# A change to a kernel

A Trainium2 kernel in raw Bass. Each change is traced through the code before it is run; then its result is given, and at the end why.

## The inputs

From the reference program:

~~~python
kernel_name = 'mk_cond_resid_d4_seqx_r4_4c448d'
~~~

The reference program's inputs, by name, type and shape:

~~~text
x: float32 [4, 512, 256]
itok_B_0_8: int32 [4]
itok_B_0_7: int32 [4]
itok_B_0_2: int32 [4]
L0_cond_W1: float32 [10, 256, 64]
L0_cond_b1: float32 [10, 64]
L0_cond_W2: float32 [10, 64, 256]
L0_cond_b2: float32 [10, 256]
L0_cond_gamma: float32 [10, 256]
L0_cond_beta: float32 [10, 256]
L1_cond_weight: float32 [8, 256, 256]
L1_cond_bias: float32 [8, 256]
L2_cond_expert_wi: float32 [4, 256, 1024]
L2_cond_expert_wo: float32 [4, 1024, 256]
L2_cond_share_wi: float32 [3, 256, 1024]
L2_cond_share_wo: float32 [3, 1024, 256]
L2_cond_gate_vecs: float32 [3, 4]
L2_cond_gate_w1: float32 [1024, 256]
L2_cond_gate_w2: float32 [256, 4]
L3_cond_W1: float32 [256, 64]
L3_cond_b1: float32 [64]
L3_cond_v: float32 [64]
~~~

## The kernel

This version passes the check below. Parts that the changes do not touch are left out, as marked.

~~~python
from contextlib import ExitStack
import concourse.bass as bass
from concourse import mybir
ALU = mybir.AluOpType
ACT = mybir.ActivationFunctionType
AX = mybir.AxisListType
F32 = mybir.dt.float32
F32R = mybir.dt.float32r
BF16 = mybir.dt.bfloat16
I32 = mybir.dt.int32
P = 128
NEG = -1e30
LN_EPS = 1e-5
GATE_TEMP = 0.1
class Steps:
    def __init__(self, sem, names, first=0):
        self.sem, self.names, self.first = sem, names.split(), first
    def at(self, i, name):
        return i * len(self.names) + (self.names.index(name) + 1 - self.first * len(self.names))
# ... lines 20 to 25 left out
):
    B, S, D = x.shape
    KD = D // P
    R = S // P
    A = L0_W1.shape[2]
# ... lines 31 to 40 left out
    NT = L2_gate_vecs.shape[0]
    NE = L2_gate_vecs.shape[1]
    assert PAIRS % RING == 0 and HALVES % 2 == 0 and HP == 2
    A_SLOT = dict(xT=22, hid=24, subj_w=25, adapt=26, stats=27, xb=28, norm=28, normT=30, x1_hi=31, x1_lo=33, y=34, base=37)
    GATE_PART = 38
    C_SLOT = dict(gate=1, logits=2, gates=3, comb=3, x3_split=5, rows=6, val=8, att=8, scores=10, prefix=11, suffix=12,
                  max=13, arg=14, exp=14, prob_hi=15, prob_lo=15, out=20)
# ... lines 48 to 54 stand in the diff
        def psum(name, shape):
            return ctx.enter_context(nc.psum_tensor(name, shape, F32))
        def sem(name):
            return ctx.enter_context(nc.semaphore(name))
        ident = sb("ident", [P, P])
        ones = sb("ones", [P, P])
        rel_sign = sb("rel_sign", [P, R, S], BF16)
        jcol_i = sb("jcol_i", [P, R], I32)
        jcol = sb("jcol", [P, 2, R])
        zeros = sb("zeros", [P, S], BF16)
        half_pow = sb("half_pow", [P, R])
        type_bc_i = sb("type_bc_i", [P, B], I32)
# ... lines 67 to 87 left out
        w1_hi = sb("w1_hi", [P, KD, A], F32R)
        w1_lo = sb("w1_lo", [P, KD, A], F32R)
        w2 = sb("w2", [A + 1, D])
        w2_hi = sb("w2_hi", [A + 1, D], F32R)
        w2_lo = sb("w2_lo", [A + 1, D], F32R)
        b1 = sb("b1", [A, 1])
        gamma = sb("gamma", [P, KD])
        beta = sb("beta", [P, KD])
        subj_w = sb("subj_w", [P, KD, D])
        subj_wT_hi = sb("subj_wT_hi", [P, KD, D], F32R)
        subj_wT_lo = sb("subj_wT_lo", [P, KD, D], F32R)
        subj_b = sb("subj_b", [P, KD])
        xbT = sb("xbT", [P, KD, S])
# ... lines 101 to 111 left out
        opT_hi = sb("opT_hi", [P, KD, S], F32R)
        opT_lo = sb("opT_lo", [P, KD, S], F32R)
# ... lines 114 to 143 left out
        prob = sb("prob", [P, R, S])
# ... lines 145 to 152 left out
        ps_net = psum("ps_net", [P, 2, KD, S])
        ps_side = psum("ps_side", [P, 2, S])
        types_in, small_in, gate_in = sem("types_in"), sem("small_in"), sem("gate_in")
        x0_in = [sem("x0_in0"), sem("x0_in1")]
        x_in, w1_in, a_in, subj_in, out_stored = sem("x_in"), sem("w1_in"), sem("a_in"), sem("subj_in"), sem("out_stored")
        raw_in = [sem("raw_in0"), sem("raw_in1")]
        zeros_ready, const_ready, const_step, rel_ready, att_w_ready = (
            sem("zeros_ready"), sem("const_ready"), sem("const_step"), sem("rel_ready"), sem("att_w_ready"))
        par_step, par_exp_done, par_l2_ready = sem("par_step"), sem("par_exp_done"), sem("par_l2_ready")
        x2_hi_ready, x2_lo_ready = sem("x2_hi_ready"), sem("x2_lo_ready")
        w_hi_ready, w_lo_ready = sem("w_hi_ready"), sem("w_lo_ready")
        hid_done, hid_hi_ready, hid_lo_ready = sem("hid_done"), sem("hid_hi_ready"), sem("hid_lo_ready")
        net_chunk_done = sem("net_chunk_done")
        evac_act, evac_dve, base_ready = sem("evac_act"), sem("evac_dve"), sem("base_ready")
        a_pe = Steps(sem("a_pe"), "xT0 xT1 hid subj_wT adapt0 adapt1 normT0 normT1 y0 y1", 1)
        a_act = Steps(sem("a_act"), "xhi0 xhi1 hid subj_w_hi x1hi0 x1hi1", 1)
# ... lines 169 to 179 stand in the diff
                                    "val_hi val_lo prefix suffix max1 max2 max3 "
                                    "arg0 arg1 arg2 phi0 plo0 phi1 phi2 plo2 phi3 plo3 "
                                    "den0 rden0 out0 out1 den1 rden1 out2 out3")
        c_pool = Steps(sem("c_pool"), "arg3 plo1")
        e_pe = Steps(sem("e_pe"), "gate_h logits rows0 att0 rows1 att1 score_row score_col out0 out1 out2 out3")
        e_act = Steps(sem("e_act"), "last0 gate_exp gated0 gated1 gated2 x3hi0 x3hi1 att0 rows0 att1 rows1 val_hi score_col max0 exp0 exp1 exp2 exp3 late0 late1 late2 late3")
        e_dve = Steps(sem("e_dve"), "par mask gate_h gate_max gate_rec gates comb0 comb1 comb2 comb3 last1 ones x3lo0 x3lo1 "
# ... lines 187 to 189 left out
        e_pool = Steps(sem("e_pool"), "comb0 comb1 comb2 val_lo arg3 plo1 late0 late1 late2 late3")
        block = ctx.enter_context(nc.Block())
        def f32(ap):
            return ap.bitcast(F32)
        def c_steps(i, final):
            return (e_pe, e_act, e_dve, e_pool, 0) if final else (c_pe, c_act, c_dve, c_pool, i)
        def score_banks(final):
            return (ps_net[:, 1, 0], ps_net[:, 1, 1]) if final else (ps_side[:, 1], ps_side[:, 0])
# ... lines 198 to 201 left out
        def rows_half(h):
            return slice(h * HS, (h + 1) * HS)
# ... lines 204 to 220 left out
        def _(sp):
# ... lines 222 to 224 left out
            def load_params(i):
# ... lines 226 to 228 left out
                with nc.allow_non_contiguous_dma(reason="a few vectors, one element to a partition"):
                    sp.dma_start(w1[:], L0_W1[la].rearrange("o (k p) a -> p (o k) a", p=P)).then_inc(w1_in, 16)
                    sp.dma_start(b1[:], L0_b1[la].rearrange("o a -> a o")).then_inc(w1_in, 16)
                    sp.dma_start(w2[0:A], L0_W2[la].rearrange("o a d -> (o a) d")).then_inc(a_in, 16)
                    sp.dma_start(w2[A:A + 1], L0_b2[la]).then_inc(a_in, 16)
                    sp.dma_start(gamma[:], L0_gamma[la].rearrange("o (k p) -> p (o k)", p=P)).then_inc(a_in, 16)
                    sp.dma_start(beta[:], L0_beta[la].rearrange("o (k p) -> p (o k)", p=P)).then_inc(a_in, 16)
                    sp.dma_start(subj_w[:], L1_weight[su].rearrange("o (k p) d -> p (o k) d", p=P)).then_inc(subj_in, 16)
                    sp.dma_start(subj_b[:], L1_bias[su].rearrange("o (k p) -> p (o k)", p=P)).then_inc(subj_in, 16)
# ... lines 238 to 257 left out
            def batch(b, first, last):
                kind = sp.value_load(type_row[0:1, bass.ds(b, 1)], min_val=0, max_val=NT - 1)
                for h in range(HALVES):
                    if not (first and h == 0):
                        load_half(b, h, kind)
                    if h == 4 and not last:
                        if first:
                            sp.wait_ge(p_dve.sem, p_dve.at(0, "x2T1"))
                        else:
                            sp.wait_ge(a_dve.sem, a_dve.at(b, "x2T1"))
# ... lines 268 to 272 left out
            for h in range(2):
                rows = slice(h * R // 2, (h + 1) * R // 2)
                sp.dma_start(x_rows[:, rows], x[0:1, rows_half(h)].rearrange("o (r p) d -> p (o r) d", p=P)).then_inc(x0_in[h], 16)
# ... lines 276 to 287 left out
        def _(pe):
# ... lines 289 to 306 left out
            def transpose_subj(bank):
                for k in range(KD):
                    for o in range(KD):
                        c = k * D + o * P
                        last = nc.tensor.transpose(bank[:, c:c + P], subj_w[:, o, k * P:(k + 1) * P], ident[:])
                return last
# ... lines 313 to 318 left out
            def stage_a(slot, i, after_c):
# ... lines 320 to 328 left out
                if slot == A_SLOT["subj_w"]:
                    pe.wait_ge(subj_in, 32 * (i + 1))
                    pe.wait_ge(a_dve.sem, a_dve.at(i, "xlo1"))
                    transpose_subj(ps_side[:, 1]).then_inc(a_pe.sem, 1)
                if slot == A_SLOT["hid"]:
                    pe.wait_ge(a_act.sem, a_act.at(i, "xhi1"))
                    pe.wait_ge(a_dve.sem, a_dve.at(i, "xlo0"))
                    pe.wait_ge(a_pool.sem, a_pool.at(i, "w1_lo"))
                    product(ps_side[0:A, 0], [(w1_hi[:, k], w1_lo[:, k], opT_hi[:, k], opT_lo[:, k]) for k in range(KD)],
                            (a_dve.sem, a_dve.at(i, "xlo1"))).then_inc(a_pe.sem, 1)
                if slot == A_SLOT["adapt"]:
                    for t in range(2):
                        if t == 0:
                            pe.wait_ge(a_pool.sem, a_pool.at(i, "w2_lo"))
                            pe.wait_ge(a_dve.sem, a_dve.at(i, "hid_lo"))
                        else:
                            pe.wait_ge(a_dve.sem, a_dve.at(i, "subj_w_lo"))
                        adapt_half(ps_side[:, t], t).then_inc(a_pe.sem, 1)
                if 0 <= slot - A_SLOT["normT"] < KD:
                    k = slot - A_SLOT["normT"]
                    pe.wait_ge(a_dve.sem, a_dve.at(i, "norm"))
                    for r in range(R):
                        last = nc.tensor.transpose(ps_side[:, k, r * P:(r + 1) * P], norm[:, r, k * P:(k + 1) * P], ident[:])
                    last.then_inc(a_pe.sem, 1)
                if 0 <= slot - A_SLOT["y"] < KD:
                    o = slot - A_SLOT["y"]
                    pe.wait_ge(a_act.sem, a_act.at(i, "x1hi0"))
                    product(ps_side[:, o], [(subj_wT_hi[:, k, o * P:(o + 1) * P], subj_wT_lo[:, k, o * P:(o + 1) * P],
                                             opT_hi[:, k], opT_lo[:, k]) for k in range(KD)],
                            (a_dve.sem, a_dve.at(i, "x1lo1")), (a_act.sem, a_act.at(i, "x1hi1"))).then_inc(a_pe.sem, 1)
            def prologue():
                warm = ps_net[:, 1, 1]
                pe.wait_ge(zeros_ready, 1)
                keep_warm(WARM_XT, warm)
                pe.wait_ge(const_ready, 2)
                for h in range(2):
                    pe.wait_ge(x0_in[h], 16)
                    transpose_half(ps_side[:, h], x_rows, h).then_inc(p_pe.sem, 1)
                keep_warm(WARM_HID, warm)
                for h in range(2):
                    rows = rows_half(h)
                    pe.wait_ge(p_act.sem, p_act.at(0, f"xhi{h}"))
# ... lines 371 to 383 stand in the diff
                    transpose_half(ps_side[:, h], norm, h).then_inc(p_pe.sem, 1)
                keep_warm(WARM_Y, warm)
# ... lines 386 to 392 stand in the diff
                                       [(subj_wT_hi[:, k, cols], subj_wT_lo[:, k, cols], opT_hi[:, k, rows], opT_lo[:, k, rows]) for k in range(KD)],
                                       (p_dve.sem, p_dve.at(0, f"x1lo{h}")))
                    last.then_inc(p_pe.sem, 1)
            def keep_warm(n, bank):
                for _ in range(n):
                    mm(bank, zeros[:, 0:P], zeros[:], start=True, stop=True)
            def nets_in_sbuf(i, nets):
                pe.wait_ge(evac_act, NG * i + nets)
                pe.wait_ge(evac_dve, NG * i + nets)
            def gate_terms(first_net, end_net):
                if first_net == 0:
                    pe.wait_ge(gate_in, 32)
                for o in range(KD):
                    for c in range(first_net * KD, end_net * KD):
                        last = mm(ps_side[:, 0, o:o + 1], gate_w1[:, c, o * P:(o + 1) * P], netT[:, c // KD, c % KD, 0:1],
                                  start=(o == 0 and c == 0), stop=(c == NG * KD - 1), skip_group_check=True)
                return last
            def gate_logits():
                for o in range(KD):
                    last = mm(ps_side[:, 1, 0:NG], gate_h[:, o], gate_w2[:, o], start=(o == 0), stop=(o == KD - 1))
                return last
            def transpose_rows(t):
                for r in (2 * t, 2 * t + 1):
                    for k in range(KD):
                        c = (r % 2) * D + k * P
                        last = nc.tensor.transpose(ps_side[:, t, c:c + P], x3T[:, k, r * P:(r + 1) * P], ident[:])
# ... lines 419 to 561 left out
            def batch(b, first, last):
                for q in range(SLOTS):
# ... lines 564 to 568 left out
                    if q == (END_GATE_PART if last else GATE_PART):
                        if not last:
                            pe.wait_ge(a_dve.sem, a_dve.at(b + 1, "x2T0"))
# ... lines 572 to 592 left out
        def _(act):
            fn = nc.scalar.activation
            def stage_a(slot, i, after_c):
                if 0 <= slot - A_SLOT["xT"] < KD:
# ... lines 597 to 600 left out
                    fn(opT_hi[:, k], ps_side[:, k], ACT.Copy).then_inc(a_act.sem, 1)
                if slot == A_SLOT["hid"]:
                    act.wait_ge(a_pe.sem, a_pe.at(i, "hid"))
                    fn(hT[:], ps_side[0:A, 0], ACT.Relu, bias=b1[:]).then_inc(a_act.sem, 1)
                if slot == A_SLOT["subj_w"]:
                    act.wait_ge(a_pe.sem, a_pe.at(i, "subj_wT"))
                    fn(subj_wT_hi[:].rearrange("p k d -> p (k d)"), ps_side[:, 1], ACT.Copy).then_inc(a_act.sem, 1)
                if 0 <= slot - A_SLOT["x1_hi"] < KD:
                    k = slot - A_SLOT["x1_hi"]
                    act.wait_ge(a_dve.sem, a_dve.at(i, f"x1T{k}"))
                    fn(opT_hi[:, k], x1T[:, k], ACT.Copy).then_inc(a_act.sem, 1)
            def stage_c(slot, i):
                if slot == C_SLOT["logits"]:
                    act.wait_ge(c_dve.sem, c_dve.at(i, "gate_max"))
                    fn(gate_e[:], ps_side[:, 1, 0:NG], ACT.Exp, bias=neg_gmax[:], accum_out=gate_sum[:]).then_inc(c_act.sem, 1)
                if slot == C_SLOT["x3_split"]:
                    for k in range(KD):
                        act.wait_ge(c_dve.sem, c_dve.at(i, f"comb{k}3"))
                        fn(opT_hi[:, k], x3T[:, k], ACT.Copy).then_inc(c_act.sem, 1)
# ... lines 620 to 623 left out
                if slot == C_SLOT["att"]:
                    act.wait_ge(c_pe.sem, c_pe.at(i, "att"))
                    fn(attT[:], ps_side[0:A, 0], ACT.Tanh, bias=att_b[:]).then_inc(c_act.sem, 1)
                attention(slot, i, False)
            def attention(slot, i, final):
                pe_s, act_s, dve_s, pool_s, n = c_steps(i, final)
                if slot == C_SLOT["scores"]:
                    act.wait_ge(pe_s.sem, pe_s.at(n, "score_col"))
                    fn(score_col[:], score_banks(final)[1][:, 0:R], ACT.Copy).then_inc(act_s.sem, 1)
                if slot == C_SLOT["suffix"]:
                    act.wait_ge(dve_s.sem, dve_s.at(n, "prefix"))
                    fn(max_row[:], prefix_max[:, 1:S + 1], ACT.Identity, bias=c_buffers(final)[0][:, 3:4]).then_inc(act_s.sem, 1)
                if 0 <= slot - C_SLOT["exp"] < R:
# ... lines 637 to 640 left out
                    fn(prob[:, l], prob[:, l], ACT.Exp, bias=score_col[:, l:l + 1]).then_inc(act_s.sem, 1)
            def copy_rows(t, dst):
                return fn(dst[:, 2 * t:2 * t + 2].rearrange("p r d -> p (r d)"), ps_side[:, t], ACT.Copy)
            def last_gates(slot):
                if slot == END_GATE - 1:
                    act.wait_ge(net_chunk_done, (B - 1) * SLOTS + HALF0_END + 1)
                    fn(netT[:, NG - 1, :, 0:HS], ps_net[:, (NETS - 1) % 2, 0].rearrange("p (k s) -> p k s", k=KD), ACT.Copy).then_inc(e_act.sem, 1)
                if slot == END_GATE:
                    act.wait_ge(e_dve.sem, e_dve.at(0, "gate_max"))
                    fn(gate_e[:], ps_side[:, 1, 0:NG], ACT.Exp, bias=neg_gmax[:], accum_out=gate_sum[:]).then_inc(e_act.sem, 1)
                if slot == END_GATE + 1:
                    act.wait_ge(e_dve.sem, e_dve.at(0, "gates"))
                    for n in range(NG - 1):
                        half = netT[:, n, :, rows_half(1)]
                        fn(half, half, ACT.Copy, scale=gates[:, n:n + 1]).then_inc(e_act.sem, 1)
            def last_rows():
                _, x3_end, vh, _ = c_buffers(True)
                for h in range(2):
                    act.wait_ge(e_dve.sem, e_dve.at(0, "last1" if h else "comb3"))
                    fn(opT_hi[:, :, rows_half(h)], x3T[:, :, rows_half(h)], ACT.Copy).then_inc(e_act.sem, 1)
                for h in range(2):
                    act.wait_ge(e_pe.sem, e_pe.at(0, f"att{h}"))
                    fn(attT[:, rows_half(h)], ps_hid[0:A, h, 0:HS], ACT.Tanh, bias=att_b[:]).then_inc(e_act.sem, 1)
# ... lines 664 to 666 left out
                fn(vh[:, :, 0:D], x3_end[:], ACT.Copy).then_inc(e_act.sem, 1)
            def split_weights(b, p, free):
                w, half = p % RING, p // HP
                act.wait_ge(raw_in[half % 2], 32 * ((HALVES // 2) * b + half // 2 + 1))
                if free:
                    act.wait_ge(net_chunk_done, b * SLOTS + 2 * (p - RING) + 2)
                c = slice((p % HP) * 2 * P, (p % HP + 1) * 2 * P)
                fn(wi_hi[:, w], raw_wi[:, half % 2, :, c], ACT.Copy)
                fn(wo_hi[:, w], raw_wo[:, half % 2, 2 * (p % HP):2 * (p % HP) + 2], ACT.Copy).then_inc(w_hi_ready, 1)
            def split_x2(b):
                for k in range(KD):
                    act.wait_ge(a_dve.sem, a_dve.at(b, f"x2T{k}"))
                    fn(x2T_hi[:, k], next_x2T[:, k], ACT.Copy).then_inc(x2_hi_ready, 1)
            def evacuate(b, net):
# ... lines 681 to 688 left out
                if net >= 2:
                    fn(netT[:, net - 1, 0], ps_net[:, net % 2, 0], ACT.Copy).then_inc(evac_act, 1)
            def batch(b, first, last):
                for q in range(SLOTS):
# ... lines 693 to 695 left out
                    fn(hid_hi[:, q % 2], ps_hid[:, q % 2], ACT.Relu).then_inc(hid_hi_ready, 1)
                    if first and q == 0:
                        act.wait_ge(par_step, 2)
                        fn(gate_prob[:], gate_prob[:], ACT.Exp, scale=1.0 / GATE_TEMP).then_inc(par_exp_done, 1)
                    p = pair_to_split(q, last)
                    if p is not None and p < PAIRS:
                        split_weights(b, p, not (first and p < RING))
                    elif p is not None:
                        split_weights(b + 1, p - PAIRS, True)
# ... lines 705 to 716 left out
            def halves(bank):
                return bank.rearrange("p (k s) -> p k s", k=KD)
            kind = act.value_load(type_id.rearrange("(o b) -> o b", o=1)[0:1, 0:1], min_val=0, max_val=NT - 1)
            for h in range(2):
                act.wait_ge(p_pe.sem, p_pe.at(0, f"xT{h}"))
                fn(opT_hi[:, :, rows_half(h)], halves(ps_side[:, h]), ACT.Copy).then_inc(p_act.sem, 1)
            e, cols = bass.ds(kind, 1), slice(0, F // 2)
            act.dma_start(raw_wi[:, 0], L2_expert_wi[e, :, cols].rearrange("o (k p) f -> p (o k) f", p=P)).then_inc(raw_in[0], 16)
            act.dma_start(raw_wo[:, 0], L2_expert_wo[e, cols].rearrange("o (c p) d -> p (o c) d", p=P)).then_inc(raw_in[0], 16)
# ... lines 726 to 733 stand in the diff
            with nc.allow_non_contiguous_dma(reason="two vectors, one element to a partition"):
                act.dma_start(att_b[:], L3_b1.rearrange("(a o) -> a o", o=1)).then_inc(small_in, 16)
                act.dma_start(att_v[:], L3_v.rearrange("(a o) -> a o", o=1)).then_inc(small_in, 16)
            act.dma_start(att_w[:], L3_W1.rearrange("(k p) a -> p k a", p=P)).then_inc(small_in, 16)
# ... lines 738 to 747 stand in the diff
            split_weights(0, 2, False)
            batch(0, True, False)
            with act.Fori(1, B - 1) as b:
                batch(b, False, False)
            batch(B - 1, False, True)
            last_rows()
            for q in range(SLOTS):
                attention(q, B - 1, True)
            for t in range(R):
                act.wait_ge(e_dve.sem, e_dve.at(0, "late_rden"))
                fn(norm[:, t], out_bank(t, "late")[:, 0:D], ACT.Copy, scale=rden_late[:, t:t + 1]).then_inc(e_act.sem, 1)
        @block.vector
        def _(dve):
            v = nc.vector
            def stage_a(slot, i):
                def here(name):
                    dve.wait_ge(a_dve.sem, a_dve.at(i, name))
                if slot == A_SLOT["xT"]:
                    dve.wait_ge(w1_in, 32 * (i + 1))
                    v.tensor_copy(w1_hi[:], w1[:]).then_inc(a_dve.sem, 1)
                if 0 <= slot - A_SLOT["xT"] < KD:
                    k = slot - A_SLOT["xT"]
                    dve.wait_ge(a_act.sem, a_act.at(i, f"xhi{k}"))
                    v.tensor_tensor(opT_lo[:, k], ps_side[:, k], f32(opT_hi[:, k]), ALU.subtract).then_inc(a_dve.sem, 1)
                if slot == A_SLOT["xT"] + 1:
                    dve.wait_ge(a_in, 64 * (i + 1))
                    v.tensor_copy(w2_hi[:], w2[:]).then_inc(a_dve.sem, 1)
                if slot == A_SLOT["hid"]:
# ... lines 776 to 778 left out
                    v.tensor_tensor(hT_lo[0:A], hT[:], f32(hT_hi[0:A]), ALU.subtract).then_inc(a_dve.sem, 1)
                if slot == A_SLOT["subj_w"]:
                    dve.wait_ge(a_act.sem, a_act.at(i, "subj_w_hi"))
                    v.tensor_tensor(subj_wT_lo[:].rearrange("p k d -> p (k d)"), ps_side[:, 1],
                                    f32(subj_wT_hi[:].rearrange("p k d -> p (k d)")), ALU.subtract).then_inc(a_dve.sem, 1)
                if slot == A_SLOT["adapt"]:
                    for t in range(2):
                        dve.wait_ge(a_pe.sem, a_pe.at(i, f"adapt{t}"))
                        rows = slice(2 * t, 2 * t + 2)
                        v.tensor_tensor(norm[:, rows].rearrange("p r d -> p (r d)"), ps_side[:, t],
                                        x_rows[:, rows].rearrange("p r d -> p (r d)"), ALU.add).then_inc(a_dve.sem, 1)
                if slot == A_SLOT["stats"]:
                    here("sum1")
                    norm_steps(slice(0, R), here, lambda ins: ins.then_inc(a_dve.sem, 1))
                if slot == A_SLOT["xb"]:
                    here("xlo1")
                    for k in range(KD):
                        v.scalar_tensor_tensor(out=xbT[:, k], in0=f32(opT_hi[:, k]), scalar=beta[:, k:k + 1], in1=f32(opT_lo[:, k]),
                                               op0=ALU.add, op1=ALU.add).then_inc(a_dve.sem, 1)
                if slot == A_SLOT["norm"]:
                    dve.wait_ge(a_pool.sem, a_pool.at(i, "rstd"))
                    for r in range(R):
                        last = v.tensor_scalar(norm[:, r], norm[:, r], mean[:, r:r + 1], rstd[:, r:r + 1], ALU.subtract, ALU.mult)
                    last.then_inc(a_dve.sem, 1)
                if 0 <= slot - A_SLOT["normT"] < KD:
                    k = slot - A_SLOT["normT"]
                    dve.wait_ge(a_pe.sem, a_pe.at(i, f"normT{k}"))
                    here(f"xb{k}")
                    v.scalar_tensor_tensor(out=x1T[:, k], in0=ps_side[:, k], scalar=gamma[:, k:k + 1], in1=xbT[:, k],
                                           op0=ALU.mult, op1=ALU.add).then_inc(a_dve.sem, 1)
                if slot == A_SLOT["x1_lo"]:
                    here("x1T1")
                    for k in range(KD):
                        dve.wait_ge(a_act.sem, a_act.at(i, f"x1hi{k}"))
                        v.tensor_tensor(opT_lo[:, k], x1T[:, k], f32(opT_hi[:, k]), ALU.subtract).then_inc(a_dve.sem, 1)
                if 0 <= slot - A_SLOT["y"] < KD:
                    k = slot - A_SLOT["y"]
                    dve.wait_ge(a_pe.sem, a_pe.at(i, f"y{k}"))
                    v.scalar_tensor_tensor(out=next_x2T[:, k], in0=ps_side[:, k], scalar=subj_b[:, k:k + 1], in1=x1T[:, k],
                                           op0=ALU.add, op1=ALU.add).then_inc(a_dve.sem, 1)
            def make_mask(i, final):
                _, _, dve_s, _, n = c_steps(i, final)
# ... lines 821 to 827 stand in the diff
                if part == 0:
                    dve.wait_ge(pe_s.sem, pe_s.at(n, "gate_h"))
                    for o in range(KD):
                        last = v.tensor_scalar(gate_h[:, o], ones[:], ps_side[:, 0, o:o + 1], 0.0, ALU.mult, ALU.max)
                    last.then_inc(dve_s.sem, 1)
                if part == 1:
                    dve.wait_ge(pe_s.sem, pe_s.at(n, "logits"))
                    v.tensor_reduce(neg_gmax[:], ps_side[:, 1, 0:NG], AX.X, ALU.max, negate=True).then_inc(dve_s.sem, 1)
                if part == 2:
# ... lines 837 to 839 left out
                    v.tensor_scalar(gates[:], gate_e[:], gate_rec[:, 0:1], None, ALU.mult).then_inc(dve_s.sem, 1)
                    dve.wait_ge(dve_s.sem, dve_s.at(n, "gates"))
                    dve.wait_ge(base_ready, i + 1)
            def last_gates(slot):
# ... lines 844 to 850 left out
                for n in {END_GATE: (0,), END_GATE + 1: (1, 2), END_GATE + 2: (3,)}.get(slot, ()):
# ... lines 852 to 854 left out
                    v.scalar_tensor_tensor(out=half, in0=netT[:, n, :, rows_half(0)], scalar=gates[:, n:n + 1], in1=half,
                                           op0=ALU.mult, op1=ALU.add).then_inc(e_dve.sem, 1)
            def last_rows():
# ... lines 858 to 860 left out
                v.scalar_tensor_tensor(out=half, in0=ps_net[:, (NETS - 1) % 2, 1].rearrange("p (k s) -> p k s", k=KD),
                                       scalar=gates[:, NG - 1:NG], in1=half, op0=ALU.mult, op1=ALU.add).then_inc(e_dve.sem, 1)
# ... lines 863 to 865 left out
                for h in range(2):
                    dve.wait_ge(e_act.sem, e_act.at(0, f"x3hi{h}"))
                    v.tensor_tensor(opT_lo[:, :, rows_half(h)], x3T[:, :, rows_half(h)], f32(opT_hi[:, :, rows_half(h)]), ALU.subtract).then_inc(e_dve.sem, 1)
            def stage_c(slot, i):
                def here(name):
                    dve.wait_ge(c_dve.sem, c_dve.at(i, name))
# ... lines 872 to 878 left out
                if 0 <= slot - C_SLOT["comb"] < 2:
                    for n in (2 * (slot - C_SLOT["comb"]), 2 * (slot - C_SLOT["comb"]) + 1):
                        for k in range(KD):
                            if n > 0:
                                here(f"comb{k}{n - 1}")
                            v.scalar_tensor_tensor(out=x3T[:, k], in0=netT[:, n, k], scalar=gates[:, n:n + 1], in1=x3T[:, k],
                                                   op0=ALU.mult, op1=ALU.add).then_inc(c_dve.sem, 1)
                if slot == C_SLOT["x3_split"]:
                    for k in range(KD):
                        dve.wait_ge(c_act.sem, c_act.at(i, f"x3hi{k}"))
                        v.tensor_tensor(opT_lo[:, k], x3T[:, k], f32(opT_hi[:, k]), ALU.subtract).then_inc(c_dve.sem, 1)
                if slot == C_SLOT["val"]:
# ... lines 891 to 893 left out
                    v.tensor_tensor(val_lo[:, :, 0:D], x3_rows[:], f32(val_hi[:, :, 0:D]), ALU.subtract).then_inc(c_dve.sem, 1)
                attention(slot, i, False)
            def attention(slot, i, final):
# ... lines 897 to 899 left out
                def here(name):
                    dve.wait_ge(dve_s.sem, dve_s.at(m, name))
# ... lines 902 to 906 left out
                if slot == C_SLOT["max"]:
                    dve.wait_ge(act_s.sem, act_s.at(m, "max0"))
                    for n, (side, c) in enumerate([(prefix_max[:, 0:S], 5), (suffix_max[:, 0:S], 4), (suffix_max[:, 1:S + 1], 5)]):
                        here(f"max{n}" if n else "suffix")
                        v.scalar_tensor_tensor(out=max_row[:], in0=side, scalar=par_c[:, c:c + 1], in1=max_row[:],
                                               op0=ALU.add, op1=ALU.max).then_inc(dve_s.sem, 1)
                if slot == C_SLOT["arg"]:
                    here("max3")
                    for l in range(R - 1):
                        v.tensor_tensor(prob[:, l], mask[:, l], max_row[:], ALU.subtract).then_inc(dve_s.sem, 1)
                if 0 <= slot - C_SLOT["prob_hi"] < R:
# ... lines 918 to 921 left out
                    v.tensor_copy(prob_hi[:, l], prob[:, l]).then_inc(dve_s.sem, 1)
                    if l != 1:
                        here(f"phi{l}")
                        v.tensor_tensor(prob_lo[:, l], prob[:, l], f32(prob_hi[:, l]), ALU.subtract).then_inc(dve_s.sem, 1)
# ... lines 926 to 931 left out
            def output(n, i, mode):
# ... lines 933 to 942 left out
                for t in tiles:
                    v.scalar_tensor_tensor(out=out_rows[:, t], in0=out_bank(t, mode)[:, 0:D], scalar=rden[:, t:t + 1], in1=x3_c[:, t],
                                           op0=ALU.mult, op1=ALU.add).then_inc(dve_s.sem, 1)
            step = [0]
            def link(ins):
                step[0] += 1
                ins.then_inc(par_step, 1)
                dve.wait_ge(par_step, step[0])
            def parameters(slot):
# ... lines 952 to 958 left out
                if slot == 1:
# ... lines 960 to 962 left out
                    for t in range(NT):
                        ins = v.tensor_scalar(gate_prob[:, t * NE:(t + 1) * NE], gate_prob[:, t * NE:(t + 1) * NE],
                                              gv_sum[:, t:t + 1], None, ALU.mult)
                    link(ins)
                if slot == 2:
                    dve.wait_ge(types_in, 16)
                    link(v.tensor_copy(type_bc[:], type_bc_i[:]))
                    for t in range(NT):
                        ins = v.tensor_scalar(onehot[:, :, t], type_bc[:], float(t), None, ALU.is_equal)
                    link(ins)
                if slot == 3:
                    for e in range(2):
                        diag = gate_prob[:, e:e + (NT - 1) * (NE + 1) + 1:NE + 1]
                        for t in range(NT):
                            ins = v.tensor_scalar(pick[:, :, t], onehot[:, :, t], diag[:, t:t + 1], None, ALU.mult)
                        link(ins)
                        link(v.tensor_reduce(par_v[:, :, e:e + 1], pick[:], AX.X, ALU.add))
                if slot == 4:
                    v.tensor_tensor(par_v[:, :, 2], onehot[:, :, 1], onehot[:, :, 0], ALU.subtract)
                    for t in range(NT):
                        ins = v.tensor_scalar(par_v[:, :, 3 + t], onehot[:, :, t], -NEG, NEG, ALU.mult, ALU.add)
                    link(ins)
                if slot in (5, 6):
                    dve.wait_ge(rel_ready, 1)
                    for r in (2 * (slot - 5), 2 * (slot - 5) + 1):
                        cnt = par_v[:, :, 6 + r]
# ... lines 989 to 994 stand in the diff
                done(last)
                here("stats")
                v.tensor_tensor(mean[:, rows], stats[:, rows, 1], stats[:, rows, 4], ALU.add)
                v.tensor_tensor(mean_gap[:, rows], stats[:, rows, 1], stats[:, rows, 4], ALU.subtract)
                done(v.tensor_tensor(var_eps[:, rows], stats[:, rows, 2], stats[:, rows, 5], ALU.add))
                here("sums")
                v.tensor_scalar(mean[:, rows], mean[:, rows], 0.5, None, ALU.mult)
                v.scalar_tensor_tensor(out=mean_gap[:, rows], in0=mean_gap[:, rows], scalar=0.25, in1=mean_gap[:, rows], op0=ALU.mult, op1=ALU.mult)
                done(v.tensor_scalar(var_eps[:, rows], var_eps[:, rows], 1.0 / D, LN_EPS, ALU.mult, ALU.add))
                here("mean")
                done(v.tensor_tensor(var_eps[:, rows], var_eps[:, rows], mean_gap[:, rows], ALU.add))
            def prologue():
                def here(name):
                    dve.wait_ge(p_dve.sem, p_dve.at(0, name))
                def done(ins):
                    ins.then_inc(p_dve.sem, 1)
                def halves(bank):
                    return bank.rearrange("p (k s) -> p k s", k=KD)
                def add_x(h):
                    dve.wait_ge(p_pe.sem, p_pe.at(0, f"adapt{h}"))
                    t = slice(2 * h, 2 * h + 2)
                    done(v.tensor_tensor(norm[:, t].rearrange("p r d -> p (r d)"), ps_net[:, 0, h], x_rows[:, t].rearrange("p r d -> p (r d)"), ALU.add))
                    here(f"sum{h}")
                def statistics(h):
                    norm_steps(slice(2 * h, 2 * h + 2), lambda name: here(f"{name}{h}"), done)
                def normalise(h):
                    dve.wait_ge(p_pool.sem, p_pool.at(0, f"rstd{h}"))
# ... lines 1022 to 1035 stand in the diff
                    done(last)
                def x1_lo(h):
                    rows = rows_half(h)
                    dve.wait_ge(p_act.sem, p_act.at(0, f"x1hi{h}"))
                    done(v.tensor_tensor(opT_lo[:, :, rows], x1T[:, :, rows], f32(opT_hi[:, :, rows]), ALU.subtract))
                def add_y(h):
                    dve.wait_ge(p_pe.sem, p_pe.at(0, f"y{h}"))
                    for k in range(KD):
                        last = v.scalar_tensor_tensor(out=next_x2T[:, k, rows_half(h)], in0=halves(ps_hid[:, h])[:, k], scalar=subj_b[:, k:k + 1],
                                                      in1=x1T[:, k, rows_half(h)], op0=ALU.add, op1=ALU.add)
                    done(last)
                def x2_lo(h):
                    rows = rows_half(h)
                    dve.wait_ge(x2_hi_ready, h + 1)
                    v.tensor_tensor(x2T_lo[:, :, rows], next_x2T[:, :, rows], f32(x2T_hi[:, :, rows]), ALU.subtract).then_inc(x2_lo_ready, 1)
                dve.wait_ge(w1_in, 32)
                done(v.tensor_copy(w1_hi[:], w1[:]))
                for h in range(2):
                    dve.wait_ge(p_act.sem, p_act.at(0, f"xhi{h}"))
                    done(v.tensor_tensor(opT_lo[:, :, rows_half(h)], halves(ps_side[:, h]), f32(opT_hi[:, :, rows_half(h)]), ALU.subtract))
                dve.wait_ge(a_in, 64)
                done(v.tensor_copy(w2_hi[:], w2[:]))
                for h in range(2):
                    rows = rows_half(h)
                    dve.wait_ge(p_act.sem, p_act.at(0, f"hid{h}"))
                    done(v.tensor_copy(hT_hi[0:A, rows], hT[:, rows]))
                    here(f"hhi{h}")
                    done(v.tensor_tensor(hT_lo[0:A, rows], hT[:, rows], f32(hT_hi[0:A, rows]), ALU.subtract))
# ... lines 1064 to 1078 stand in the diff
                x2_lo(0)
                add_y(1)
                x2_lo(1)
            def split_x2(b):
                for k in range(KD):
                    dve.wait_ge(x2_hi_ready, KD * b + k + 1)
                    v.tensor_tensor(x2T_lo[:, k], next_x2T[:, k], f32(x2T_hi[:, k]), ALU.subtract).then_inc(x2_lo_ready, 1)
            def evacuate(b, net):
                dve.wait_ge(net_chunk_done, b * SLOTS + (net + 1) * CH)
                if net == 1:
                    dve.wait_ge(evac_act, NG * b + 1)
                    both = netT[:, 0].rearrange("p k s -> p (k s)")
                    v.scalar_tensor_tensor(out=both, in0=ps_net[:, 1].rearrange("p k s -> p (k s)"), scalar=par_l2[:, 1:2], in1=both,
                                           op0=ALU.mult, op1=ALU.add).then_inc(evac_dve, 1)
                if net >= 2:
                    v.tensor_copy(netT[:, net - 1, 1], ps_net[:, net % 2, 1]).then_inc(evac_dve, 1)
            def batch(b, first, last):
                for q in range(SLOTS):
                    dve.wait_ge(hid_hi_ready, b * SLOTS + q + 1)
                    v.scalar_tensor_tensor(out=hid_lo[:, q % 2], in0=ps_hid[:, q % 2], scalar=0.0, in1=f32(hid_hi[:, q % 2]),
                                           op0=ALU.max, op1=ALU.subtract).then_inc(hid_lo_ready, 1)
# ... lines 1100 to 1140 left out
        def _(pool):
            g = nc.gpsimd
            def stage_a(slot, i):
                if slot == A_SLOT["xT"]:
                    pool.wait_ge(a_dve.sem, a_dve.at(i, "w1_hi"))
                    g.tensor_tensor(w1_lo[:], w1[:], f32(w1_hi[:]), ALU.subtract).then_inc(a_pool.sem, 1)
                    pool.wait_ge(a_dve.sem, a_dve.at(i, "w2_hi"))
                    g.tensor_tensor(w2_lo[:], w2[:], f32(w2_hi[:]), ALU.subtract).then_inc(a_pool.sem, 1)
# ... lines 1149 to 1151 left out
            def attention(slot, i, final):
                _, _, dve_s, pool_s, n = c_steps(i, final)
                if slot == C_SLOT["arg"]:
                    pool.wait_ge(dve_s.sem, dve_s.at(n, "max3"))
                    g.tensor_tensor(prob[:, R - 1], mask[:, R - 1], max_row[:], ALU.subtract).then_inc(pool_s.sem, 1)
                if slot == C_SLOT["prob_lo"] + 1:
                    l = 1
                    pool.wait_ge(dve_s.sem, dve_s.at(n, f"phi{l}"))
                    g.tensor_tensor(prob_lo[:, l], prob[:, l], f32(prob_hi[:, l]), ALU.subtract).then_inc(pool_s.sem, 1)
            def last_rows():
                pool.wait_ge(base_ready, B)
                half = x3T[:, :, rows_half(1)]
                for n in range(NG - 1):
# ... lines 1165 to 1167 left out
                    g.tensor_tensor(half, netT[:, n, :, rows_half(1)], half, ALU.add).then_inc(e_pool.sem, 1)
                _, x3_end, vh, vl = c_buffers(True)
                pool.wait_ge(e_act.sem, e_act.at(0, "val_hi"))
                g.tensor_tensor(vl[:, :, 0:D], x3_end[:], f32(vh[:, :, 0:D]), ALU.subtract).then_inc(e_pool.sem, 1)
            def split_weights(b, p):
                w, half = p % RING, p // HP
                pool.wait_ge(w_hi_ready, b * PAIRS + p + 1)
                c = slice((p % HP) * 2 * P, (p % HP + 1) * 2 * P)
                t = slice(2 * (p % HP), 2 * (p % HP) + 2)
                g.tensor_tensor(wi_lo[:, w], raw_wi[:, half % 2, :, c], f32(wi_hi[:, w]), ALU.subtract)
                g.tensor_tensor(wo_lo[:, w], raw_wo[:, half % 2, t], f32(wo_hi[:, w]), ALU.subtract).then_inc(w_lo_ready, 1)
            def batch(b, first, last):
                for q in range(SLOTS):
                    p = pair_to_split(q, last)
                    if p is not None and p < PAIRS:
                        split_weights(b, p)
                    elif p is not None:
                        split_weights(b + 1, p - PAIRS)
# ... lines 1186 to 1189 left out
                    if q == (END_BASE if last else A_SLOT["base"]):
# ... lines 1191 to 1193 left out
                        g.tensor_tensor(x3T[:], f32(x2T_hi[:]), f32(x2T_lo[:]), ALU.add).then_inc(base_ready, 1)
# ... lines 1195 to 1199 left out
            g.iota(jcol_i[:], pattern=[[P, R]], base=0, channel_multiplier=1).then_inc(const_ready, 1)
            pool.wait_ge(const_ready, 3)
            pool.wait_ge(p_dve.sem, p_dve.at(0, "w1_hi"))
            g.tensor_tensor(w1_lo[:], w1[:], f32(w1_hi[:]), ALU.subtract).then_inc(p_pool.sem, 1)
            pool.wait_ge(p_dve.sem, p_dve.at(0, "w2_hi"))
            g.tensor_tensor(w2_lo[:], w2[:], f32(w2_hi[:]), ALU.subtract).then_inc(p_pool.sem, 1)
            for h in range(2):
# ... lines 1207 to 1212 stand in the diff
            g.tensor_copy(att_v_bc[:], att_v[:].to_broadcast([A, P]))
            g.tensor_copy(att_w_hi[:], att_w[:]).then_inc(att_w_ready, 1)
            pool.wait_ge(att_w_ready, 1)
            g.tensor_tensor(att_w_lo[:], att_w[:], f32(att_w_hi[:]), ALU.subtract).then_inc(att_w_ready, 1)
            rel = prob[:].bitcast(I32)
# ... lines 1218 to 1225 stand in the diff
            batch(B - 1, False, True)
            last_rows()
            for q in range(SLOTS):
                attention(q, B - 1, True)
            for t in range(R):
                pool.wait_ge(e_act.sem, e_act.at(0, f"late{t}"))
                g.tensor_tensor(norm[:, t], norm[:, t], x3_rows[:, t], ALU.add).then_inc(e_pool.sem, 1)
# ... lines 1233 to 1254 left out
~~~

## The check

Each version is built for the chip and then run in the instruction-level simulator with its race detector on. The run must end, and the outputs must be finite and agree with the reference within bounds. A version can fail by a data race, a semaphore race, a deadlock, NaN or inf, wrong values, a read of memory that it has not written, or a refusal by the build. The simulator fills memory that was never written with NaN and refuses most reads of bytes that still belong to an earlier tile.

## Change 1, to the kernel above

~~~diff
--- before.py
+++ after.py
@@ -48,7 +48,7 @@
     HS = S // 2
     HALF0_END = SLOTS - CH // 2 - 1
     END_BASE, END_GATE_PART, END_GATE = SLOTS // 2 + 2, HALF0_END, HALF0_END + 2
-    WARM_XT, WARM_HID, WARM_ADAPT, WARM_NORM, WARM_Y, WARM_OUT = 10, 4, 4, 18, 4, 8
+    WARM_XT, WARM_HID, WARM_ADAPT, WARM_SUBJ, WARM_NORM, WARM_Y, WARM_OUT = 10, 2, 3, 5, 2, 6, 8
     with ExitStack() as ctx:
         def sb(name, shape, dt=F32):
             return ctx.enter_context(nc.sbuf_tensor(name, shape, dt))
@@ -169,11 +169,11 @@
         a_dve = Steps(sem("a_dve"), "w1_hi xlo0 xlo1 w2_hi hid_hi hid_lo subj_w_lo sum0 sum1 stats sums mean var_eps "
                                     "xb0 xb1 norm x1T0 x1T1 x1lo0 x1lo1 x2T0 x2T1", 1)
         a_pool = Steps(sem("a_pool"), "w1_lo w2_lo rstd", 1)
-        p_pe = Steps(sem("p_pe"), "xT0 xT1 hid0 hid1 subj_wT adapt0 adapt1 normT0 normT1 y0 y1")
-        p_act = Steps(sem("p_act"), "xhi0 xhi1 hid0 hid1 subj_w_hi x1hi0 x1hi1")
-        p_dve = Steps(sem("p_dve"), "w1_hi xlo0 xlo1 w2_hi hhi0 hlo0 hhi1 hlo1 sum0 stats0 sums0 mean0 var_eps0 sum1 subj_w_lo "
-                                    "stats1 sums1 mean1 var_eps1 norm0 xb0 x1T0 norm1 x1lo0 xb1 x1T1 x1lo1 x2T0 x2T1")
-        p_pool = Steps(sem("p_pool"), "w1_lo w2_lo rstd0 rstd1")
+        p_pe = Steps(sem("p_pe"), "xT0 xT1 hid0 hid1 adapt0 adapt1 subj_wT normT0 normT1 y0 y1")
+        p_act = Steps(sem("p_act"), "xhi0 xhi1 hid0 hid1 xb0 xb1 subj_w_hi subj_w x1hi0 x1hi1")
+        p_dve = Steps(sem("p_dve"), "w1_hi xlo0 xlo1 w2_hi hhi0 hlo0 hhi1 hlo1 sum0 stats0 sums0 mean0 var_eps0 sum1 norm0 "
+                                    "stats1 sums1 mean1 var_eps1 x1T0 norm1 x1lo0 x1T1 x1lo1 x2T0 x2T1")
+        p_pool = Steps(sem("p_pool"), "w1_lo w2_lo rstd0 rstd1 subj_w_lo")
         c_pe = Steps(sem("c_pe"), "gate_h logits rows0 rows1 att score_row score_col out0 out1 out2 out3")
         c_act = Steps(sem("c_act"), "gate_exp x3hi0 x3hi1 rows0 rows1 att score_col max0 exp0 exp1 exp2 exp3")
         c_dve = Steps(sem("c_dve"), "par mask gate_h gate_max gate_rec gates comb00 comb10 comb01 comb11 comb02 comb12 comb03 comb13 x3lo0 x3lo1 "
@@ -371,13 +371,14 @@
                     pe.wait_ge(p_pool.sem, p_pool.at(0, "w1_lo"))
                     product(ps_hid[0:A, h, 0:HS], [(w1_hi[:, k], w1_lo[:, k], opT_hi[:, k, rows], opT_lo[:, k, rows]) for k in range(KD)],
                             (p_dve.sem, p_dve.at(0, f"xlo{h}"))).then_inc(p_pe.sem, 1)
-                pe.wait_ge(subj_in, 32)
-                transpose_subj(ps_net[:, 1, 0]).then_inc(p_pe.sem, 1)
                 keep_warm(WARM_ADAPT, warm)
                 for h in range(2):
                     pe.wait_ge(p_pool.sem, p_pool.at(0, "w2_lo"))
                     pe.wait_ge(p_dve.sem, p_dve.at(0, f"hlo{h}"))
                     adapt_half(ps_net[:, 0, h], h).then_inc(p_pe.sem, 1)
+                keep_warm(WARM_SUBJ, warm)
+                pe.wait_ge(subj_in, 32)
+                transpose_subj(ps_net[:, 1, 0]).then_inc(p_pe.sem, 1)
                 keep_warm(WARM_NORM, warm)
                 for h in range(2):
                     pe.wait_ge(p_dve.sem, p_dve.at(0, f"norm{h}"))
@@ -386,7 +387,7 @@
                 for h in range(2):
                     rows = rows_half(h)
                     pe.wait_ge(p_act.sem, p_act.at(0, f"x1hi{h}"))
-                    pe.wait_ge(p_dve.sem, p_dve.at(0, "subj_w_lo"))
+                    pe.wait_ge(p_pool.sem, p_pool.at(0, "subj_w_lo"))
                     for o in range(KD):
                         cols = slice(o * P, (o + 1) * P)
                         last = product(ps_hid[:, h, o * HS:(o + 1) * HS],
@@ -726,8 +727,14 @@
             for h in range(2):
                 act.wait_ge(p_pe.sem, p_pe.at(0, f"hid{h}"))
                 fn(hT[:, rows_half(h)], ps_hid[0:A, h, 0:HS], ACT.Relu, bias=b1[:]).then_inc(p_act.sem, 1)
+            act.wait_ge(a_in, 64)
+            for h in range(2):
+                for k in range(KD):
+                    last = fn(xbT[:, k, rows_half(h)], halves(ps_side[:, h])[:, k], ACT.Identity, bias=beta[:, k:k + 1])
+                last.then_inc(p_act.sem, 1)
             act.wait_ge(p_pe.sem, p_pe.at(0, "subj_wT"))
             fn(subj_wT_hi[:].rearrange("p k d -> p (k d)"), ps_net[:, 1, 0], ACT.Copy).then_inc(p_act.sem, 1)
+            fn(prob[:, 0], ps_net[:, 1, 0], ACT.Copy).then_inc(p_act.sem, 1)
             act.wait_ge(subj_in, 32)
             act.dma_start(type_bc_i[:], type_id.rearrange("(o b) -> o b", o=1).to_broadcast([P, B])).then_inc(types_in, 16)
             act.dma_start(gate_vecs[:], L2_gate_vecs.rearrange("(o t) e -> o (t e)", o=1).to_broadcast([P, NT * NE])).then_inc(small_in, 16)
@@ -738,10 +745,10 @@
             act.dma_start(gate_w2[:], L2_gate_w2.rearrange("(k p) g -> p k g", p=P)).then_inc(gate_in, 16)
             act.dma_start(gate_w1[:], L2_gate_w1.rearrange("(c p) d -> p c d", p=P)).then_inc(gate_in, 16)
             split_weights(0, 0, False)
-            split_weights(0, 1, False)
             for h in range(2):
                 act.wait_ge(p_dve.sem, p_dve.at(0, f"x1T{h}"))
                 fn(opT_hi[:, :, rows_half(h)], x1T[:, :, rows_half(h)], ACT.Copy).then_inc(p_act.sem, 1)
+            split_weights(0, 1, False)
             for h in range(2):
                 act.wait_ge(p_dve.sem, p_dve.at(0, f"x2T{h}"))
                 fn(x2T_hi[:, :, rows_half(h)], next_x2T[:, :, rows_half(h)], ACT.Copy).then_inc(x2_hi_ready, 1)
@@ -821,7 +828,6 @@
                 par_c = c_buffers(final)[0]
                 v.tensor_copy(par_c[:], par[:, bass.ds(i * NPAR, NPAR)]).then_inc(dve_s.sem, 1)
                 dve.wait_ge(dve_s.sem, dve_s.at(n, "par"))
-                dve.wait_ge(rel_ready, 1)
                 v.tensor_scalar(mask[:], rel_sign[:], par_c[:, 2:3], NEG, ALU.is_equal, ALU.mult).then_inc(dve_s.sem, 1)
             def gate_chain(part, i, final):
                 pe_s, act_s, dve_s, _, n = c_steps(i, final)
@@ -989,6 +995,9 @@
                         link(v.tensor_scalar(cnt, onehot[:, :, 0], jcol[:, 0, r:r + 1], None, ALU.mult))
                         link(v.scalar_tensor_tensor(out=cnt, in0=onehot[:, :, 1], scalar=jcol[:, 1, r:r + 1], in1=cnt, op0=ALU.mult, op1=ALU.add))
                         link(v.scalar_tensor_tensor(out=cnt, in0=onehot[:, :, 2], scalar=float(S - 1), in1=cnt, op0=ALU.mult, op1=ALU.add))
+                if 7 <= slot < 7 + R:
+                    r = slot - 7
+                    link(v.tensor_scalar(rel_sign[:, r], prob[:, r].bitcast(I32), 1.0, -1.0, ALU.min, ALU.max))
             def norm_steps(rows, here, done):
                 for r in range(rows.start, rows.stop):
                     last = v.bn_stats(stats[:, r], norm[:, r])
@@ -1022,14 +1031,9 @@
                     for r in (2 * h, 2 * h + 1):
                         last = v.tensor_scalar(norm[:, r], norm[:, r], mean[:, r:r + 1], rstd[:, r:r + 1], ALU.subtract, ALU.mult)
                     done(last)
-                def shift(h):
-                    for k in range(KD):
-                        last = v.scalar_tensor_tensor(out=xbT[:, k, rows_half(h)], in0=f32(opT_hi[:, k, rows_half(h)]), scalar=beta[:, k:k + 1],
-                                                      in1=f32(opT_lo[:, k, rows_half(h)]), op0=ALU.add, op1=ALU.add)
-                    done(last)
                 def add_norm(h):
                     dve.wait_ge(p_pe.sem, p_pe.at(0, f"normT{h}"))
-                    here(f"xb{h}")
+                    dve.wait_ge(p_act.sem, p_act.at(0, f"xb{h}"))
                     for k in range(KD):
                         last = v.scalar_tensor_tensor(out=x1T[:, k, rows_half(h)], in0=halves(ps_side[:, h])[:, k], scalar=gamma[:, k:k + 1],
                                                       in1=xbT[:, k, rows_half(h)], op0=ALU.mult, op1=ALU.add)
@@ -1064,15 +1068,11 @@
                 add_x(0)
                 statistics(0)
                 add_x(1)
-                dve.wait_ge(p_act.sem, p_act.at(0, "subj_w_hi"))
-                done(v.tensor_tensor(subj_wT_lo[:].rearrange("p k d -> p (k d)"), ps_net[:, 1, 0], f32(subj_wT_hi[:].rearrange("p k d -> p (k d)")), ALU.subtract))
+                normalise(0)
                 statistics(1)
-                normalise(0)
-                shift(0)
                 add_norm(0)
                 normalise(1)
                 x1_lo(0)
-                shift(1)
                 add_norm(1)
                 x1_lo(1)
                 add_y(0)
@@ -1207,6 +1207,9 @@
                 rows = slice(2 * h, 2 * h + 2)
                 pool.wait_ge(p_dve.sem, p_dve.at(0, f"var_eps{h}"))
                 g.tensor_tensor(rstd[:, rows], var_eps[:, rows], half_pow[:, rows], ALU.pow).then_inc(p_pool.sem, 1)
+            pool.wait_ge(p_act.sem, p_act.at(0, "subj_w"))
+            g.tensor_tensor(subj_wT_lo[:].rearrange("p k d -> p (k d)"), prob[:, 0], f32(subj_wT_hi[:].rearrange("p k d -> p (k d)")),
+                            ALU.subtract).then_inc(p_pool.sem, 1)
             for p in range(AHEAD):
                 split_weights(0, p)
             pool.wait_ge(small_in, 64)
@@ -1218,8 +1221,7 @@
             g.iota(rel, pattern=[[-P, R], [1, S]], base=0, channel_multiplier=-1).then_inc(const_ready, 1)
             pool.wait_ge(const_ready, 4)
             g.tensor_scalar(jcol[:, 0], jcol_i[:], 1.0, None, ALU.add)
-            g.tensor_scalar(jcol[:, 1], jcol_i[:], -1.0, float(S), ALU.mult, ALU.add)
-            g.tensor_scalar(rel_sign[:], rel, 1.0, -1.0, ALU.min, ALU.max).then_inc(rel_ready, 1)
+            g.tensor_scalar(jcol[:, 1], jcol_i[:], -1.0, float(S), ALU.mult, ALU.add).then_inc(rel_ready, 1)
             batch(0, True, False)
             with pool.Fori(1, B - 1) as b:
                 batch(b, False, False)
~~~

### Trace

1. The hunks, in diff order.
   - WARM constants: new counts, and WARM_SUBJ added.
   - Steps lists: `subj_wT` moves after `adapt1` in p_pe. p_act gains `xb0 xb1` and `subj_w`. p_dve loses `subj_w_lo xb0 xb1` and reorders `norm0`. p_pool gains `subj_w_lo`.
   - PE prologue: the subj transposes into `ps_net[:, 1, 0]` now follow adapt. The y product waits on p_pool for `subj_w_lo`.
   - ACT: writes `xbT` from `ps_side[:, h]` plus beta, and copies `ps_net[:, 1, 0]` into `prob[:, 0]`. `split_weights(0, 1, ...)` moves after the x1 copies.
   - DVE: mask drops its `rel_ready` wait. `parameters` slots 7 to 10 write `rel_sign`. `shift` and the subj subtract are gone, and `normalise(0)` comes before `statistics(1)`.
   - Pool: writes `subj_wT_lo` from `prob[:, 0]`. `rel_ready` is now raised by the `jcol` op.

2. Constants and shapes. The PE list "10, 2, 3, 5, 2, 6, 8" has seven values for seven names. R = S // P, and `ps_side` is [P, 2, S] in fp32. `rel_sign` uses R slots, and "phi3" and "exp3" give R = 4, so S = 512. Each `ps_side[:, h]` is then 2048 bytes, one bank, and with HS = 256 and KD = 2 it holds the two k blocks of one half.

3. p_pe count. Issue order is xT0, xT1, hid0, hid1, adapt0, adapt1, subj, normT0, normT1, y0, y1. Subj is the 7th increment, and the list puts `subj_wT` 7th.

4. p_act count. The printed ACT order is xhi0, xhi1 (1, 2), hid0, hid1 (3, 4), `last.then_inc` per half (5, 6), subj_w_hi (7), the prob copy (8), then x1hi0, x1hi1 (9, 10). The list agrees.

5. p_dve count. After hlo1 (8):
   - sum0 9, stats0 10, sums0 11, mean0 12, var_eps0 13, sum1 14, norm0 15
   - stats1 to var_eps1 16 to 19
   - add_norm(0) gives x1T0 20, norm1 21, x1lo0 22, x1T1 23, x1lo1 24, then x2T0 and x2T1.

   This matches the list, so each wait on p_dve meets the increment its name means.

6. p_pool: w1_lo, w2_lo, rstd0, rstd1, subj_w_lo, so the value is 5. The Pool subtract stands after the rstd loop.

7. Is there a cycle? ACT at xb waits `a_in` 64, a load from SP with no dependence on ACT. DVE's add_norm(0) waits xb0, which ACT reaches after hid1. PE hid1 needs xlo1. Pool's subj_w_lo needs p_act 8, which needs subj_wT, which follows adapt1, and that needs hlo1. ACT's `split_weights(0, 0)` needs only raw_in[0]. x1hi0 needs x1T0 only. No engine waits on a later step of its own chain.

8. Can ACT's new reads of `ps_side[:, h]` meet DVE's xlo reads of the same bank? ACT has waited hid{h}, and the PE product waits `p_dve.at(0, f"xlo{h}")`. The xlo reads are therefore done before xb starts.

9. Can ACT's new reads of `ps_side[:, h]` meet the next writer of that bank? The next writer is PE: `transpose_half(ps_side[:, h], norm, h)`. The only wait printed directly before it is `pe.wait_ge(p_dve.sem, p_dve.at(0, f"norm{h}"))`.
   - For h = 0, norm0 is p_dve 15. Backwards, `normalise(0)` waits rstd0, which needs var_eps0, sum0, adapt0, then hlo0, hid0.
   - In DVE program order add_x(1) comes earlier, which brings adapt1, hlo1 and `p_act.at(0, "hid1")`, p_act value 4. The xb0 increment is value 5.
   - The first DVE wait on xb0 stands in add_norm(0), after norm0 has been signalled and after DVE has waited for normT0 itself.

10. Could another PE wait cover it? Between hid and normT, PE waits w2_lo (Pool, from DVE w2_hi), hlo{h} (DVE) and `subj_in` 32 (a DMA). w2_hi waits `a_in`, which orders the beta load and not ACT's read. The helpers `adapt_half` and `transpose_half` have left-out bodies, but both are unchanged, and stage A also uses `adapt_half` with its own semaphores. The name xb did not exist in p_act before. The next PE wait on p_act is x1hi{h}, after normT.

11. What did the old code do? `shift` read opT_hi and opT_lo in SBUF, so ps_side was free after xlo, and the PE's wait on xlo in the hid product was enough. The change moves the read back to PSUM and extends the bank's life without giving PE a wait.

12. The second half. norm1 comes after add_norm(0), so p_act 5 is covered. xb1 is value 6, first waited in add_norm(1), and add_norm(1) waits normT1 first. Bank `ps_side[:, 1]` has the same gap. ACT's xb1 read and PE's normT1 write are unordered.

13. In likely timing the xb activations run right after hid1, long before norm0. The values may well come out right, but no chain of semaphores orders read before write. A race detector that follows order rather than luck reports it. The Trainium skill states that engines sync only through semaphores and that PSUM accesses on one bank × quadrant by two engines need a guard.

14. `ps_net[:, 1, 0]` has two ACT reads, then the nets write there. PE's y waits subj_w_lo, which waits p_act 8, so these reads close. Adapt uses `ps_net[:, 0, h]` and warm uses `ps_net[:, 1, 1]`, different banks.

15. `prob[:, 0]` is D·KD = 512 wide, matching S. Pool reads it after p_act 8, and its own later iota rewrites it. Between the two, Pool waits `att_w_ready` 1, raised by its own `tensor_copy` after the subtract, which orders the rewrite after the read. Pool reads no PSUM in the new op, since `prob` is SBUF. Pool's `subj_wT_lo` output is SBUF F32R, as DVE's was.

16. Does DVE slot 7 read `prob` only after the iota? Slots 5 and 6 wait `rel_ready` 1. It is raised by the jcol op, after Pool's `wait_ge(const_ready, 4)` for the iota. `link` waits each rel_sign write, so mask's removed wait is covered on DVE. Whether the caller runs slots up to 10 stands in left-out lines.

17. Reload of beta: SP waits x2T1, which follows x1T1 and xb1, so ACT's beta read is safe. ACT's x1hi0 overwrites opT_hi after x1T0, which follows hid by normT0.

18. The finding: the PE transposes of norm into `ps_side[:, 0]` and `ps_side[:, 1]` are unordered with ACT's new reads for `xbT`. This holds on every schedule as a missing order. No deadlock, count or operand fault ranks ahead. The forecast is a data race on the first half's bank in the prologue.

Verdict before the run: it fails with a data race (chance of passing: 10 in 100).

### Result

The version failed with a data race.

~~~text
PsumBankConflict: PSUM bank conflict (core 0): PE WRITE(ps_side) and the earlier Activation READ(ps_side) both use PSUM bank 6, partitions 0-31, and nothing orders them: the earlier instruction is Activation instruction #8 and engine PE is only synchronized with Activation instructions through #6.
Prior Instruction I-3331 : ACT Activation out=[dt.float32@xbT_set+512:[[1024, 128], [1, 256]]] in=[dt.float32@ps_side_set+256:[[1024, 128], [1, 256]], dt.float32@beta_set+1:[[2, 128], [1, 1]], 1, 0] func=ActivationFunctionType.Identity  update:S[p_act]++1
Current Instruction I-559 :  PE Matmult wait:S[p_dve]>=15 out=[dt.float32@ps_side_set:[[1024, 128], [1, 128]]] in=[dt.float32@ident_set:[[128, 128], [1, 128]], dt.float32@norm_set:[[1024, 128], [1, 128]]] start_tensor_calc=True stop_tensor_calc=True is_transpose=True tile_size=(128, 128) tile_position=(0, 0) 
~~~

## Trying a fix

Steps 9 and 12 found this. PSUM bank 6 is `ps_side[:, 0]`; Activation #8, I-3331, is the second read of xb0, while `S[p_dve]>=15` (norm0) brings PE only through #6. PE needs xb0, and likewise xb1 for `ps_side[:, 1]`, before each norm transpose.

~~~diff
--- before.py
+++ after.py
@@ -383,4 +383,5 @@
                 for h in range(2):
                     pe.wait_ge(p_dve.sem, p_dve.at(0, f"norm{h}"))
+                    pe.wait_ge(p_act.sem, p_act.at(0, f"xb{h}"))
                     transpose_half(ps_side[:, h], norm, h).then_inc(p_pe.sem, 1)
                 keep_warm(WARM_Y, warm)
~~~

Each xb increment stands on the last read of its half, so the new wait orders both reads before PE overwrites the bank. ACT reaches xb0 and xb1 after hid1 and `a_in`, and neither depends on normT, so no cycle arises. No count changes. The remaining risk is a fault hidden behind the first, such as the reuse of `prob` or the `parameters` slots 7 to 10, whose calls stand in left-out lines. Chance of passing: 87 in 100.

The patched version passed the check.

The pass confirms that the added wait orders both halves' reads before the norm transposes; the patched version was not run on a chip. The patch cures the fault. PE gives up only the freedom to start a norm transpose before the matching xb reads end, which was the race itself. The `prob` reuse and `parameters` slots 7 to 10, which the forecast left open behind left-out lines, raised no fault.

## Why change 1 failed

The rule that decides the case stands in the message and on the Trainium skill's PSUM page: accesses by two engines to one bank and quadrant must be ordered.

Before the change `shift` read `opT_hi` and `opT_lo` in SBUF, and the hid products' waits on the xlo subtracts protected the bank.

On a chip the result could be wrong, through a bank collision or because ACT fills `xbT` from overwritten data; timing may usually hide it (not run).

The trace in hindsight. The forecast was right. Steps 9 and 12 decided it and hold: the waits behind norm0 reach back only to p_act 4, while xb0 is 5, and xb1 has the same gap. Step 11 gave the cause.

The recounts in steps 4 and 5 hold: p_act gives xb0 5, xb1 6 and the `prob` copy 8; p_dve gives norm0 15 and norm1 21.

The message names only the first half. The second gap, xb1 against normT1, is closed in the patched version by the same line with h = 1. Step 16 left open whether `parameters` reaches slot 10, in left-out lines; the patched version's pass makes that likely. Step 8 relied on `product` waiting for its last argument, and step 10 on helper bodies that are left out. Step 13's remark on timing is a guess, and nothing rests on it.

To carry over. When a change moves a read from an SBUF copy back to the PSUM bank the copy came from, on another engine, find the next writer of that bank and check that its waits reach the new read's own semaphore value. A consumer's wait that comes after that write does not protect it.
